# A change to a kernel

A Trainium2 kernel in raw Bass. Each change is traced through the code before it is run; then its result is given, and at the end why.

## The inputs

From the reference program:

~~~python
kernel_name = 'mk_decoder_postln_d2_seqx_r8_0c5b99'
~~~

The reference program's inputs, by name, type and shape:

~~~text
x: float32 [32, 64, 128]
ctx_1024: float32 [32, 64, 128]
L0_attn_Wq: float32 [128, 128]
L0_attn_Wk: float32 [128, 128]
L0_attn_Wv: float32 [128, 128]
L0_attn_Wo: float32 [128, 128]
L0_xattn_Wq: float32 [128, 128]
L0_xattn_Wk: float32 [128, 128]
L0_xattn_Wv: float32 [128, 128]
L0_xattn_Wp: float32 [128, 128]
L0_xattn_bp: float32 [128]
L0_xattn_ln_g: float32 [8]
L0_xattn_ln_b: float32 [8]
L0_ffn_w_gate: float32 [352, 128]
L0_ffn_w_up: float32 [352, 128]
L0_ffn_w_down: float32 [128, 352]
L1_attn_cpe1_w: float32 [128, 1, 3]
L1_attn_cpe1_b: float32 [128]
L1_attn_norm1_g: float32 [128]
L1_attn_norm1_b: float32 [128]
L1_attn_in_w: float32 [128, 128]
L1_attn_in_b: float32 [128]
L1_attn_actp_w: float32 [128, 128]
L1_attn_actp_b: float32 [128]
L1_attn_dwc_w: float32 [128, 1, 3]
L1_attn_dwc_b: float32 [128]
L1_attn_qk_w: float32 [128, 256]
L1_attn_qk_b: float32 [256]
L1_attn_lepe_w: float32 [128, 1, 3]
L1_attn_lepe_b: float32 [128]
L1_attn_out_w: float32 [128, 128]
L1_attn_out_b: float32 [128]
L1_attn_cpe2_w: float32 [128, 1, 3]
L1_attn_cpe2_b: float32 [128]
L1_attn_norm2_g: float32 [128]
L1_attn_norm2_b: float32 [128]
L1_attn_fc1_w: float32 [128, 512]
L1_attn_fc1_b: float32 [512]
L1_attn_fc2_w: float32 [512, 128]
L1_attn_fc2_b: float32 [128]
L1_xattn_Wq: float32 [128, 128]
L1_xattn_bq: float32 [128]
L1_xattn_Wk: float32 [128, 128]
L1_xattn_bk: float32 [128]
L1_xattn_Wv: float32 [128, 128]
L1_xattn_bv: float32 [128]
L1_xattn_Wo: float32 [128, 128]
L1_xattn_bo: float32 [128]
L1_ffn_W_router: float32 [128, 8]
L1_ffn_W_gate: float32 [8, 128, 256]
L1_ffn_b_gate: float32 [8, 256]
L1_ffn_W_up: float32 [8, 128, 256]
L1_ffn_b_up: float32 [8, 256]
L1_ffn_W_out: float32 [8, 256, 128]
L1_ffn_b_out: float32 [8, 128]
~~~

## The kernel

This version passes the check below. Parts that the changes do not touch are left out, as marked.

~~~python
from contextlib import ExitStack
import numpy as np
import concourse.bass as bass
from concourse import mybir
F32 = mybir.dt.float32
BF16 = mybir.dt.bfloat16
I32 = mybir.dt.int32
U32 = mybir.dt.uint32
ALU = mybir.AluOpType
ACT = mybir.ActivationFunctionType
AX = mybir.AxisListType.X
B, S, D = 32, 64, 128
H, DK = 16, 8
P = 128
# ... lines 15 to 19 left out
STREAMS = 2
PASSES = CHUNKS // STREAMS
# ... lines 22 to 24 left out
FFN, FFN_PAD, BLOCK = 352, 384, 16
KC = FFN_PAD // P
HID = 512
EXPERTS, EM = 8, 256
ABOVE_TIE = float(np.float32(1.0 - 2.0 ** -23))
MAGIC = 1.5 * 2.0 ** 22
COLS = ["x_ln_g", "x_ln_b", "cpe1_b", "n1_g", "n1_b", "in_b", "actp_b", "dwc_b", "q_b", "k_b", "lepe_b",
        "out_b", "cpe2_b", "n2_g", "n2_b", "fc2_b", "bq", "bk", "bv",
        "cpe1_w0", "cpe1_w1", "cpe1_w2", "dwc_w0", "dwc_w1", "dwc_w2", "lepe_w0", "lepe_w1", "lepe_w2",
        "cpe2_w0", "cpe2_w1", "cpe2_w2"]
COL = {n: k for k, n in enumerate(COLS)}
MATS = ["a0_q", "a0_qs", "a0_k", "a0_ks", "a0_v", "a0_o", "a1_q", "a1_k", "a1_v", "a1_o",
        "in", "actp", "q", "k", "out", "a2_q", "a2_k", "a2_v", "a2_o"]
MAT = {n: k for k, n in enumerate(MATS)}
TABLES = [("ident", P), ("rope", P), ("diag", P), ("cos_q", S), ("sin_q", S), ("cos_k", S), ("sin_k", S),
# ... lines 40 to 42 left out
    TAB[_n] = (_w, _w + _c)
    _w += _c
# ... lines 45 to 51 stand in the diff
                 "roped 1", "roped 2", "kv_sum 1", "l_den 1", "l_num 1", "att_turned 1", "out_proj 1",
                 "n_turned 2", "n_back 2", "fc1_done 1", "fc1_done 2", "fc1_done 3", "fc1_done 4", "fc2_done 1")
# ... lines 54 to 106 left out
def decoder(nc, x_in, ctx_in, mats_in, cols_in, fp4_gu_in, fp4_d_in, fc1_in, fc1b_in, fc2_in, bp_in, bo_in,
            router_in, wg_in, wu_in, eb_in, wo_in, bout_in, tables_in, cmask_in, identb_in, out):
    with ExitStack() as ctx:
        def sb(name, shape, dt=F32):
            return ctx.enter_context(nc.sbuf_tensor(name, shape, dt))
        def sem(name):
            return ctx.enter_context(nc.semaphore(name))
        cleared = []
        def placed(t, at, *shape):
            size = int(np.prod(shape))
            letters = "abc"[:len(t.shape) - 1]
            flat = t[(slice(None),) * len(t.shape)].rearrange(f"p {' '.join(letters)} -> p ({' '.join(letters)})")
            assert at + size <= flat.shape[1]
            names = "uvw"[:len(shape)]
            return flat[:, at:at + size].rearrange(f"p ({' '.join(names)}) -> p {' '.join(names)}",
                                                   **dict(zip(names, shape)))
        def signal(name):
            s = sem(name)
            cleared.append(s)
            return s
        mats = sb("mats", [P, len(MATS), P])
        cols = sb("cols", [P, len(COLS)])
        tabs = sb("tabs", [P, TABLE_W])
        cmask = sb("cmask", [P, S], BF16)
        identb = sb("identb", [P, P], BF16)
        gu_w = sb("gu_w", [P, 2 * FFN_PAD])
        d_w = sb("d_w", [P, KC, P])
        fc1 = sb("fc1", [P, HID])
        fc1b = sb("fc1b", [P, HID // P])
        fc2 = sb("fc2", [P, HID // P, P])
        bp = sb("bp", [P, P])
        bo = sb("bo", [P, P])
        router = sb("router", [P, EXPERTS])
        wg = sb("wg", [P, EXPERTS, EM])
        wu = sb("wu", [P, EXPERTS, EM])
        eb = sb("eb", [P, 2, EXPERTS * 2])
        wo = sb("wo", [P, EXPERTS * 2, P])
        bout = sb("bout", [EXPERTS, P])
        cw1 = sb("cw1", [P, 2])
        minus_half = sb("minus_half", [P, TILES])
        eps = sb("eps", [P, TILES])
        ps = ctx.enter_context(nc.psum_tensor("ps", [P, 8, 512], F32))
        def stream(k):
# ... lines 150 to 161 left out
            h.k4 = sb(name + "k4", [P, SEQ, GH, S])
            h.v2_all = sb(name + "v2", [P, SEQ * H + WINDOW - 2, DK + 1])
# ... lines 164 to 187 left out
            h.hq = sb(name + "hq", [P, 2, FFN_PAD])
# ... lines 189 to 274 left out
            h.x_here = sem(name + "x_here")
            h.c_here = sem(name + "c_here")
# ... lines 277 to 284 stand in the diff
            return mats[:, MAT[name], :]
        def tab(name):
            a, b = TAB[name]
            return tabs[:, a:b]
        def seqs(t):
            return t.rearrange("p (b n) -> p b n", n=S)
        def tile(t):
            return slice(P * t, P * t + P)
# ... lines 293 to 301 stand in the diff
        conv_mids_set = sem("conv_mids_set")
        v_zeros_set = sem("v_zeros_set")
# ... lines 304 to 311 stand in the diff
        spans = spans_of([s.num for s in cleared])
        block = ctx.enter_context(nc.Block())
        @block.sync
        def _(sp):
            def tiles(dram, c, k):
                return dram.rearrange("(c k t p) d -> c k p t d", k=STREAMS, t=TILES, p=P)[c, k]
            def load(c, k):
                sp.dma_start(streams[k].cin[:, :, :], tiles(ctx_in, c, k)).then_inc(streams[k].c_here, 16)
                sp.dma_start(streams[k].xin[:, :, :], tiles(x_in, c, k)).then_inc(streams[k].x_here, 16)
            def prefetch(c):
                for k, h in enumerate(streams):
                    sp.wait_ge(h.summed, TILES)
                    sp.sem_clear(h.c_here)
                    sp.sem_clear(h.x_here)
                    load(c, k)
            def close_pass():
                for t in through.values():
                    sp.wait_ge(t, 1)
                for span in spans:
                    sp.sem_clear(span)
# ... lines 332 to 356 stand in the diff
                for k, h in enumerate(streams):
                    sp.dma_start(tiles(out, c, k), h.x[:, :, :]).then_inc(h.stored, 16)
                open_pass()
            for k, h in enumerate(streams):
                sp.wait_ge(h.x_new, 6 * TILES)
                sp.wait_ge(h.stored, 16)
                sp.dma_start(tiles(out, PASSES - 1, k), h.x[:, :, :]).then_inc(last_stored, 16)
            sp.wait_ge(last_stored, 16 * STREAMS)
        @block.tensor
        def _(pe):
            def turn_x(h, sub, src, bank):
                yield
                for t in range(TILES):
                    if sub:
                        pe.wait_ge(h.x_new, (sub - 1) * TILES + t + 1)
                    ins = pe.transpose(h.ps[:, bank, tile(t)], src[:, t, :], ident)
                ins.then_inc(h.xt_turned, 1)
            def values(h, src, w, bank):
                for b in range(SEQ):
                    for half in range(2):
                        ins = pe.matmul(h.ps[S * half:S * half + S, bank + b // 4, tile(b % 4)],
                                        src[:, S * b:S * b + S], mat(w), start=True, stop=True)
                ins.then_inc(h.v_proj, 1)
            def attention_tiles(h, n, sub, causal, w_out, tail={}):
                base = n * TILES
                def turn_probs(t, part):
# ... lines 383 to 386 left out
                    for j in range(4):
                        ins = pe.transpose(h.ps[:, 2, tile(j)],
                                           h.probs[:, t % 2, 8 * part + 2 * j:8 * part + 2 * j + 2, :]
                                           .rearrange("p h k -> p (h k)"), ident)
# ... lines 391 to 408 left out
                for u in range(TILES + 5):
# ... lines 410 to 427 left out
                    if 0 <= u - 3 < TILES:
# ... lines 429 to 432 left out
                        pe.transpose(h.ps[:, 3, 0:P], h.heads[:, (u - 3) % 2, :], ident).then_inc(h.heads_turned, 1)
                    if 0 <= u - 1 < TILES:
                        yield from turn_probs(u - 1, 1)
                    if 0 <= u - 2 < TILES:
# ... lines 437 to 443 left out
                        for j in range(PAIRS):
                            for b in range(2):
                                v0 = (2 * t + b) * H + 2 * j
                                ins = pe.matmul(h.ps[S * b:S * b + S, 3, 18 * j:18 * j + WINDOW * (DK + 1)],
                                                h.pT[:, t % 2, j, S * b:S * b + S],
                                                h.v2_all[:, v0:v0 + WINDOW, :].rearrange("p h e -> p (h e)"),
# ... lines 450 to 453 left out
            def project_tokens(h, j, src, w, sig):
                for t in range(TILES):
                    ins = pe.matmul(h.ps[:, j, tile(t)], src[:, tile(t)], mat(w), start=True, stop=True)
# ... lines 457 to 462 stand in the diff
                yield
                pe.wait_ge(h.hln, HEADS_NORM * (2 - j))
                for t in range(TILES):
                    ins = pe.transpose(h.ps[:, j, tile(t)], h.qk[j][:, H * t:H * t + H, :].rearrange("p h d -> p (h d)"),
                                       ident)
                ins.then_inc(h.qk_turned, 1)
            def self_attention(h):
# ... lines 470 to 472 left out
                for t in range(TILES):
                    ins = pe.transpose(h.ps[:, 0, tile(t)], h.cin[:, t, :], ident)
# ... lines 475 to 477 left out
                pe.wait_ge(mats_here, 16)
# ... lines 479 to 485 left out
                pe.wait_ge(h.q_here, 1)
                values(h, h.xT, "a0_v", 0)
# ... lines 488 to 494 stand in the diff
                yield from turn_x(h, 1, h.x, 2)
                yield
                pe.wait_ge(h.xt_here, 2)
                project_tokens(h, 0, h.xT, "a1_q", h.q_proj)
# ... lines 499 to 505 stand in the diff
                    ins = pe.transpose(h.ps[:, 3, tile(t)], h.xq[:, t, :], ident)
                ins.then_inc(h.xt_turned, 1)
                for u in range(TILES + 3):
                    if 0 <= u - 2 < TILES:
# ... lines 510 to 514 left out
                        for k in range(KC):
                            ins = pe.matmul(h.ps[:, 3, 0:P], h.hT[:, t % 2, tile(k)], d_w[:, k, :], start=k == 0, stop=k == KC - 1)
                        ins.then_inc(h.projected, 1)
                    if u < TILES:
                        yield
                        pe.wait_ge(h.xt_here, 3)
                        if u == 0:
                            pe.wait_ge(fp4_w_here, 1)
                        if u >= 1:
                            pe.wait_ge(h.hidden, u)
                        for k in range(2):
                            ins = pe.matmul(h.ps[:, k, 0:FFN], h.xT[:, tile(u)], gu_w[:, FFN_PAD * k:FFN_PAD * k + FFN],
                                            start=True, stop=True)
                        ins.then_inc(h.gated, 1)
                    if 0 <= u - 1 < TILES:
# ... lines 530 to 534 left out
                        for k in range(KC):
                            ins = pe.transpose(h.ps[:, 2, tile(k)], h.hq[:, t % 2, tile(k)], ident)
                        ins.then_inc(h.hq_turned, 1)
            def turn_tokens(h, src, bank):
                for t in range(TILES):
                    ins = pe.transpose(h.ps[:, bank, tile(t)], src[:, tile(t)], ident)
# ... lines 541 to 547 left out
            def linear_block(h):
# ... lines 549 to 592 left out
                for t in range(TILES):
                    ins = pe.transpose(h.ps[:, 2, tile(t)], h.att[:, t, :], ident)
# ... lines 595 to 608 left out
                yield
                pe.wait_ge(h.block_act, BLOCK_ACT["n_here 2"])
# ... lines 611 to 616 stand in the diff
                def fc2_part(m):
                    yield
                    pe.wait_ge(h.block_act, BLOCK_ACT[f"gelu_here {m + 1}"])
                    return pe.matmul(h.ps[:, 0, 0:TOK], fc2[:, m, :], h.gel[:, m, :], start=m == 0, stop=m == HID // P - 1)
# ... lines 621 to 631 left out
                for t in range(TILES):
                    ins = pe.transpose(h.ps[:, 1, tile(t)], h.y1[:, tile(t)], ident)
# ... lines 634 to 639 left out
                yield from attention_tiles(h, 2, 4, True, "a2_o")
            def experts(h):
# ... lines 642 to 647 stand in the diff
                ins.then_inc(h.logits, 1)
                def out_part(e):
# ... lines 650 to 653 left out
                    for t in range(TILES):
                        for m in range(2):
                            ins = pe.matmul(h.ps[:, 2, tile(t)], h.ehid[:, e % 2, m, tile(t)], wo[:, 2 * e + m, :],
                                            start=m == 0, stop=m == 1)
                    ins.then_inc(h.e_out, 1)
                for n in range(2 * EXPERTS):
# ... lines 660 to 662 left out
                    for k, w in enumerate((wg, wu)):
# ... lines 664 to 666 left out
                    if n == 1:
                        yield
                        pe.wait_ge(h.ew_here, 1)
                        for t in range(TILES):
                            ins = pe.transpose(h.ps[0:EXPERTS, 3, tile(t)], h.ew[:, t, :], ident)
                        ins.then_inc(h.ew_turned, 1)
                    if n == 2:
                        yield
                        pe.wait_ge(h.ewT_here, 1)
                        for t in range(TILES):
                            ins = pe.matmul(h.ps[:, 3, tile(t)], h.ewT[:, tile(t)], bout[:, :], start=True, stop=True)
# ... lines 678 to 681 left out
            def network(h):
                yield from self_attention(h)
                yield from cross_attention(h)
                yield from ffn(h)
# ... lines 686 to 701 stand in the diff
                weave(network(streams[0]), network(streams[1]), ORDER["pe"])
                pe.drain().then_inc(through["pe"], 1)
        @block.scalar
        def _(act):
            def take_x(h, n, bank):
                yield
                act.wait_ge(h.xt_turned, n)
                act.activation(h.xT[:, :], h.ps[:, bank, 0:TOK], ACT.Copy).then_inc(h.xt_here, 1)
# ... lines 710 to 716 stand in the diff
                        ins = act.activation(
                            h.v2[rows, 4 * q:4 * q + 4, half::2, 0:DK],
                            h.ps[rows, bank + q, :].rearrange("p (b j s d) -> p b j s d", b=4, s=2, d=DK)[:, :, :, half, :],
                            ACT.Copy)
                ins.then_inc(h.v2_here, 1)
            def spread_queries(h, n):
                yield
                act.wait_ge(h.q_here, n + 1)
                for side in range(2):
                    ins = act.activation(h.q4[:, side, :], h.qT[:, :], ACT.Copy, scale=tab("side")[:, side:side + 1])
                ins.then_inc(h.q4_here, 1)
            def spread_keys(h, n):
                yield
                act.wait_ge(h.k_here, n + 1)
                for m in range(GH):
                    ins = act.activation(h.k4[:, :, m, :], seqs(h.kT[:, :]), ACT.Copy, scale=tab("member")[:, m:m + 1])
                ins.then_inc(h.k4_here, 1)
            def square_heads(h, j):
                yield
                act.wait_ge(h.hln, HEADS_NORM * (1 - j) + 3)
# ... lines 737 to 742 stand in the diff
                base = n * TILES
                def take_probs(t, part):
# ... lines 745 to 748 left out
                    act.activation(h.pT[:, t % 2, 4 * part:4 * part + 4, :].rearrange("p j q -> p (j q)"), h.ps[:, 2, :],
                                   ACT.Copy).then_inc(h.pT_here, 1)
                for u in range(TILES + 5):
                    if 0 <= u - 1 < TILES:
                        yield from take_probs(u - 1, 0)
                    if 0 <= u - 3 < TILES:
# ... lines 755 to 757 left out
                        if bias is None:
                            ins = act.activation(h.headsT[:, t % 2, :], h.ps[:, 3, 0:P], ACT.Copy)
# ... lines 760 to 770 left out
            def self_attention(h):
                yield
                act.wait_ge(h.ct_turned, 1)
                act.activation(h.cT[:, :], h.ps[:, 0, 0:TOK], ACT.Copy).then_inc(h.ct_here, 1)
# ... lines 775 to 781 left out
            def cross_attention(h):
                yield from take_x(h, 2, 2)
                yield from take_values(h, 1, 2)
                yield from square_heads(h, 0)
# ... lines 786 to 792 stand in the diff
                        yield
                        act.wait_ge(h.gated, u + 1)
# ... lines 795 to 797 left out
                    if 0 <= u - 1 < TILES:
# ... lines 799 to 803 left out
                        act.activation(h.hT[:, t % 2, :], h.ps[:, 2, 0:FFN_PAD], ACT.Copy).then_inc(h.hT_here, 1)
            def linear_block(h):
                yield
                act.wait_ge(h.xt_turned, 4)
                act.wait_ge(conv_mids_set, 1)
                act.activation(h.a0[:, :], h.ps[:, 0, 0:TOK], ACT.Identity, scale=cw1[:, 0:1], bias=col("cpe1_b")).then_inc(h.block_act, 1)
                act.activation(h.xT[:, :], h.ps[:, 0, 0:TOK], ACT.Copy).then_inc(h.xt_here, 1)
                yield
                act.wait_ge(h.block_pe, BLOCK_PE["n_back 1"])
                act.activation(h.xn[:, :], h.ps[:, 2, 0:TOK], ACT.Identity, scale=col("n1_g"), bias=col("n1_b")).then_inc(h.block_act, 1)
                yield
                act.wait_ge(h.block_pe, BLOCK_PE["in_proj 1"])
                act.activation(h.y0[:, :], h.ps[:, 3, 0:TOK], ACT.Identity, bias=col("in_b")).then_inc(h.block_act, 1)
                yield
                act.wait_ge(h.block_act, BLOCK_ACT["y_here 1"])
                act.activation(h.y1[:, :], h.y0[:, :], ACT.Identity, scale=col("dwc_w1"), bias=col("dwc_b")).then_inc(h.block_act, 1)
                yield
                act.wait_ge(h.block_pe, BLOCK_PE["act_proj 1"])
                act.activation(h.act_res[:, :], h.ps[:, 0, 0:TOK], ACT.Silu, bias=col("actp_b")).then_inc(h.block_act, 1)
# ... lines 823 to 825 left out
                for which, bank, bias, dst, e in (("lk_proj 1", 1, "k_b", h.l_k, h.e_k), ("lq_proj 1", 2, "q_b", h.l_q, h.e_q)):
                    yield
                    act.wait_ge(h.block_pe, BLOCK_PE[which])
                    act.activation(dst[:, :], h.ps[:, bank, 0:TOK], ACT.Relu, bias=col(bias))
                    act.activation(e[:, :], h.ps[:, bank, 0:TOK], ACT.Exp, bias=col(bias)).then_inc(h.block_act, 1)
                yield
                act.wait_ge(h.block_pe, BLOCK_PE["v_turned 1"])
                for half in range(2):
                    rows = slice(S * half, S * half + S)
                    ins = act.activation(h.vz[rows, :, half, :], h.ps[rows, 3, 0:TOK].rearrange("p (t e) -> p t e", e=P), ACT.Copy)
# ... lines 836 to 838 left out
                act.activation(h.lep[:, :], h.xi[:, :], ACT.Identity, scale=col("lepe_w1"), bias=col("lepe_b")).then_inc(h.block_act, 1)
                yield
                act.wait_ge(h.block_pe, BLOCK_PE["roped 1"])
                act.activation(h.k_rope[:, :, :].rearrange("p t e -> p (t e)"), h.ps[:, 0, 0:TOK], ACT.Copy).then_inc(h.block_act, 1)
                yield
                act.wait_ge(h.block_pe, BLOCK_PE["roped 2"])
                act.activation(h.q_rope[:, :], h.ps[:, 1, 0:TOK], ACT.Copy).then_inc(h.block_act, 1)
                yield
                act.wait_ge(h.block_dve, BLOCK_DVE["x2_here 1"])
                act.activation(h.a0[:, :], h.a1[:, :], ACT.Identity, scale=cw1[:, 1:2], bias=col("cpe2_b")).then_inc(h.block_act, 1)
                yield from take_values(h, 2, 2)
                yield
                act.wait_ge(h.block_pe, BLOCK_PE["n_back 2"])
# ... lines 852 to 857 stand in the diff
            def causal_cross_attention(h):
                yield from take_x(h, 5, 3)
                yield from spread_queries(h, 2)
                yield from attention_tiles(h, 2, col("bv"))
# ... lines 862 to 867 stand in the diff
                    yield
                    act.wait_ge(h.e_proj, n + 1)
                    if n >= 2:
                        act.wait_ge(h.e_hid, n - 1)
                    act.activation(h.esg[:, n % 2, :], h.ps[:, 0, 0:TOK], ACT.Silu, bias=eb[:, 0, n:n + 1]).then_inc(h.e_silu, 1)
                    if n == 1:
                        yield
                        act.wait_ge(h.ew_turned, 1)
                        act.activation(h.ewT[:, :], h.ps[0:EXPERTS, 3, 0:TOK], ACT.Copy).then_inc(h.ewT_here, 1)
            def network(h):
                yield from self_attention(h)
                yield from cross_attention(h)
                yield from ffn(h)
# ... lines 881 to 893 stand in the diff
                weave(network(streams[0]), network(streams[1]), ORDER["act"])
                act.drain().then_inc(through["act"], 1)
        @block.vector
        def _(dve):
            def quantize(h, src, dst, blocks, sig, count):
                n = blocks * BLOCK
                v, e = h.qv[:, 0:n], h.qe[:, 0:n]
                v3 = v.rearrange("p (b k) -> p b k", k=BLOCK)
                m, rc = h.qmax[:, 0:blocks], h.qrcp[:, 0:blocks]
                def over(t):
                    return t.rearrange("p (b o) -> p b o", o=1).to_broadcast([P, blocks, BLOCK])
                dve.tensor_reduce(m, src, AX, ALU.max, apply_absolute_value=True).then_inc(sig, 1)
# ... lines 906 to 913 left out
                dve.scalar_tensor_tensor(v3, src, ABOVE_TIE, over(rc), ALU.mult, ALU.mult).then_inc(sig, 1)
# ... lines 915 to 922 left out
                dve.tensor_tensor(v, v, e, ALU.add).then_inc(sig, 1)
# ... lines 924 to 928 left out
                return dve.tensor_tensor(dst, v3, over(m), ALU.mult)
            def sum_norm(h, sub, t, y, res):
# ... lines 931 to 934 left out
                dve.tensor_tensor(h.r[:, t % 2, :], y, res, ALU.add).then_inc(h.summed, 1)
# ... lines 936 to 946 left out
            def attention_tiles(h, n, sub, res, tail={}):
                base = n * TILES
                for u in range(TILES + 5):
# ... lines 950 to 971 left out
                    if 0 <= u - 2 < TILES:
# ... lines 973 to 977 left out
                        dve.reciprocal(inv, m3[:, :, DK:DK + 1]).then_inc(h.den_here, 1)
                        yield
                        dve.wait_ge(h.den_here, base + t + 1)
                        dve.tensor_tensor(h.heads[:, t % 2, :].rearrange("p (h d) -> p h d", d=DK), m3[:, :, 0:DK],
                                          inv.to_broadcast([P, H, DK]), ALU.mult).then_inc(h.heads_here, 1)
                    if u - TILES in tail:
                        yield from tail[u - TILES](h)
            def rotated(h, j, sig, dst, here, bank, which):
# ... lines 986 to 995 left out
                dve.tensor_tensor(dst[:, :], h.t_cos[:, :], h.t_sin[:, :], ALU.add).then_inc(here, 1)
# ... lines 997 to 1002 left out
            def heads_norm(h, j):
                c = HEADS_NORM * (1 - j)
                G = TILES * H
                src = h.ps[:, j, 0:TOK].rearrange("p (h d) -> p h d", d=DK)
                def over(t):
                    return t.rearrange("p (h o) -> p h o", o=1).to_broadcast([P, G, DK])
                def newton(c):
# ... lines 1010 to 1017 left out
                    dve.scalar_tensor_tensor(h.qky, h.qkt, 1.5, h.qky, ALU.add, ALU.mult).then_inc(h.hln, 1)
                def centre(h):
# ... lines 1020 to 1024 left out
                    dve.tensor_reduce(h.qks, src, AX, ALU.add).then_inc(h.hln, 1)
                    yield
                    dve.wait_ge(h.hln, c + 1)
                    dve.tensor_scalar(h.qks, h.qks, 1.0 / DK, None, ALU.mult).then_inc(h.hln, 1)
                    yield
                    dve.wait_ge(h.hln, c + 2)
                    dve.tensor_tensor(h.qk[j], src, over(h.qks), ALU.subtract).then_inc(h.hln, 1)
                def invert(h):
                    yield
                    dve.wait_ge(h.squared, 2 - j)
                    dve.tensor_reduce(h.qkv, h.qk2[j], AX, ALU.add).then_inc(h.hln, 1)
                    yield
                    dve.wait_ge(h.hln, c + 4)
                    dve.tensor_scalar(h.qkv, h.qkv, 1.0 / DK, EPS, ALU.mult, ALU.add).then_inc(h.hln, 1)
# ... lines 1039 to 1043 left out
                    dve.tensor_scalar(h.qky.bitcast(I32), h.qkt.bitcast(I32), -1.0, float(0x5F3759DF),
                                      ALU.mult, ALU.add).then_inc(h.hln, 1)
# ... lines 1046 to 1057 left out
            def quantize_x(h, half):
# ... lines 1059 to 1064 left out
                ins = yield from quantize(h, h.x[:, tiles, :].rearrange("p t (b k) -> p (t b) k", k=BLOCK),
                                          h.xq[:, tiles, :].rearrange("p t (b k) -> p (t b) k", k=BLOCK),
                                          TOK // 2 // BLOCK, h.fq, 8 * half)
                ins.then_inc(h.ffn_x, 1)
            def ffn(h):
                yield
                yield from quantize_x(h, 1)
                for u in range(TILES + 3):
# ... lines 1073 to 1078 left out
                    if u < TILES:
# ... lines 1080 to 1084 left out
                        dve.tensor_tensor(h.hq[:, t % 2, 0:FFN], h.sg[:, t % 2, :], h.ps[:, 1, 0:FFN], ALU.mult).then_inc(h.hidden, 1)
# ... lines 1086 to 1090 left out
                            dve.wait_ge(h.ffn_x, 2)
                        h3 = h.hq[:, t % 2, 0:FFN].rearrange("p (b k) -> p b k", k=BLOCK)
# ... lines 1093 to 1103 stand in the diff
            def taps(h, n, dst, src, w):
                yield
                dve.wait_ge(h.block_act, BLOCK_ACT[f"conv_mid {n + 1}"])
                dve.scalar_tensor_tensor(seqs(dst)[:, :, 1:S], seqs(src)[:, :, 0:S - 1], col(w + "_w0"),
                                         seqs(dst)[:, :, 1:S], ALU.mult, ALU.add).then_inc(h.block_dve, 1)
                yield
                dve.wait_ge(h.block_dve, BLOCK_DVE[f"conv_left {n + 1}"])
                dve.scalar_tensor_tensor(seqs(dst)[:, :, 0:S - 1], seqs(src)[:, :, 1:S], col(w + "_w2"),
                                         seqs(dst)[:, :, 0:S - 1], ALU.mult, ALU.add).then_inc(h.block_dve, 1)
# ... lines 1113 to 1128 left out
                                            ALU.subtract, ALU.mult)
                ins.then_inc(h.block_dve, 1)
# ... lines 1131 to 1136 stand in the diff
                yield
                dve.wait_ge(h.block_act, BLOCK_ACT["elu_parts 1"])
                dve.scalar_tensor_tensor(h.l_k[:, :], h.e_k[:, :], 1.0, h.l_k[:, :], ALU.min, ALU.add).then_inc(h.block_dve, 1)
                yield
                dve.wait_ge(h.block_act, BLOCK_ACT["elu_parts 2"])
                dve.scalar_tensor_tensor(h.l_q[:, :], h.e_q[:, :], 1.0, h.l_q[:, :], ALU.min, ALU.add).then_inc(h.block_dve, 1)
                yield
                dve.wait_ge(h.block_dve, BLOCK_DVE["lqk_here 1"])
                dve.tensor_reduce(h.ksum[:, :], seqs(h.l_k[:, :]), AX, ALU.add).then_inc(h.block_dve, 1)
# ... lines 1146 to 1160 left out
                dve.tensor_scalar(h.zden[:, :], h.ps[:, 0, 0:TILES * H], 1e-6, None, ALU.add).then_inc(h.block_dve, 1)
# ... lines 1162 to 1167 left out
                dve.tensor_tensor(
                    h.att[:, :, :].rearrange("p t (h d) -> p (t h) d", d=DK), h.ps[:, 1, 0:TOK].rearrange("p (g d) -> p g d", d=DK),
                    h.zden[:, :].rearrange("p (g o) -> p g o", o=1).to_broadcast([P, TILES * H, DK]), ALU.mult
# ... lines 1171 to 1174 left out
                dve.tensor_tensor(h.lep[:, :], h.ps[:, 2, 0:TOK], h.lep[:, :], ALU.add).then_inc(h.block_dve, 1)
# ... lines 1176 to 1181 left out
                dve.scalar_tensor_tensor(h.a1[:, :], h.ps[:, 3, 0:TOK], col("out_b"), h.a0[:, :], ALU.add, ALU.add).then_inc(h.block_dve, 1)
                yield
                dve.wait_ge(h.k_proj, 3)
                dve.tensor_scalar(h.kT[:, :], h.ps[:, 1, 0:TOK], col("bk"), None, ALU.add).then_inc(h.k_here, 1)
# ... lines 1186 to 1189 left out
                dve.scalar_tensor_tensor(h.y1[:, :], h.ps[:, 0, 0:TOK], col("fc2_b"), h.a0[:, :], ALU.add, ALU.add).then_inc(h.block_dve, 1)
# ... lines 1191 to 1197 left out
            def causal_cross_attention(h):
                yield
                dve.wait_ge(h.q_proj, 3)
                dve.tensor_scalar(h.qT[:, :], h.ps[:, 0, 0:TOK], col("bq"), float(DK) ** -0.5, ALU.add, ALU.mult).then_inc(h.q_here, 1)
                yield from attention_tiles(h, 2, 4, h.resid)
            def experts(h):
# ... lines 1204 to 1248 left out
                def add_expert(e):
                    yield
                    dve.wait_ge(h.e_out, e + 1)
                    for t in range(TILES):
                        dve.wait_ge(h.e_acc, TILES * e + t + 1)
                        dve.scalar_tensor_tensor(h.acc[:, t, :], h.ps[:, 2, tile(t)], h.ew[:, t, e:e + 1], h.acc[:, t, :],
                                                 ALU.mult, ALU.add).then_inc(h.e_acc, 1)
                for n in range(2 * EXPERTS):
# ... lines 1257 to 1260 left out
                    dve.scalar_tensor_tensor(h.ehid[:, (n // 2) % 2, n % 2, :], h.ps[:, 1, 0:TOK], eb[:, 1, n:n + 1],
                                             h.esg[:, n % 2, :], ALU.add, ALU.mult).then_inc(h.e_hid, 1)
# ... lines 1263 to 1266 left out
                    if n == 2:
                        yield
                        dve.wait_ge(h.bias_mix, 1)
                        for t in range(TILES):
                            dve.tensor_tensor(h.acc[:, t, :], h.ps[:, 3, tile(t)], h.x[:, t, :], ALU.add).then_inc(h.e_acc, 1)
# ... lines 1272 to 1286 left out
            def network(h):
                yield from self_attention(h)
                yield from cross_attention(h)
                yield from ffn(h)
# ... lines 1291 to 1310 stand in the diff
                weave(network(streams[0]), network(streams[1]), ORDER["dve"])
                dve.drain().then_inc(through["dve"], 1)
        @block.gpsimd
        def _(pool):
            def rstd(h, sub, t):
# ... lines 1316 to 1318 left out
                pool.tensor_tensor(h.rs[:, t % 2:t % 2 + 1], h.mv[:, t % 2, 1:2], eps[:, 0:1], ALU.add).then_inc(h.eps_added, 1)
# ... lines 1320 to 1323 left out
            def block_rstd(h, n):
                yield
                pool.wait_ge(h.block_dve, BLOCK_DVE[f"n_mean {n + 1}"])
                pool.tensor_tensor(h.nrs[:, :].rearrange("p (t o) -> p t o", o=1), h.nmv[:, :, 1:2],
                                   eps[:, :].rearrange("p (t o) -> p t o", o=1), ALU.add).then_inc(h.block_pool, 1)
                yield
                pool.wait_ge(h.block_pool, BLOCK_POOL[f"n_eps {n + 1}"])
# ... lines 1331 to 1336 stand in the diff
                                   bias[:, :].rearrange("p (o d) -> p o d", o=1).to_broadcast([P, TILES, P]),
                                   ALU.add).then_inc(h.resid_here, 1)
# ... lines 1339 to 1341 left out
            def network(h):
                yield from norms(h, 0)
                yield from residual(h, 1, bp)
# ... lines 1345 to 1349 left out
                yield from residual(h, 4, bo)
                yield from norms(h, 4)
                yield from norms(h, 5)
# ... lines 1353 to 1361 stand in the diff
                weave(network(streams[0]), network(streams[1]), ORDER["pool"])
                pool.drain().then_inc(through["pool"], 1)
def _tables():
    c = np.arange(P)
    t = {"ident": np.eye(P)}
# ... lines 1367 to 1372 left out
    t["diag"] = c[:, None] // DK == c[None, :] // DK
    angle = np.arange(S)[None, :] * (10000.0 ** (-(c % DK // 2) * (2.0 / DK)))[:, None]
    sign = np.where(c % 2 == 0, -1.0, 1.0)[:, None]
    t["cos_k"], t["sin_k"] = np.cos(angle), sign * np.sin(angle)
    t["cos_q"], t["sin_q"] = t["cos_k"] / np.sqrt(DK), t["sin_k"] / np.sqrt(DK)
    t["head"] = c[:, None] // DK == np.arange(H)[None, :]
    t["member"] = c[:, None] // DK % GH == np.arange(GH)[None, :]
    t["side"] = c[:, None] // (DK * GH) % 2 == np.arange(2)[None, :]
# ... lines 1381 to 1384 left out
def kernel(**inputs):
# ... lines 1386 to 1390 left out
    mats = {"a0_q": a[l0 + "Wq"].T, "a0_qs": a[l0 + "Wq"][swap].T, "a0_k": a[l0 + "Wk"].T, "a0_ks": a[l0 + "Wk"][swap].T,
# ... lines 1392 to 1396 left out
    col = {"x_ln_g": np.tile(a["L0_xattn_ln_g"], H), "x_ln_b": np.tile(a["L0_xattn_ln_b"], H),
# ... lines 1398 to 1434 left out
~~~

## The check

Each version is built for the chip and then run in the instruction-level simulator with its race detector on. The run must end, and the outputs must be finite and agree with the reference within bounds. A version can fail by a data race, a semaphore race, a deadlock, NaN or inf, wrong values, a read of memory that it has not written, or a refusal by the build. The simulator fills memory that was never written with NaN and refuses most reads of bytes that still belong to an earlier tile.

## Change 1, to the kernel above

~~~diff
--- before.py
+++ after.py
@@ -45,7 +45,7 @@
 TABLE_W = _w
 WINDOW = 12
 HEADS_NORM = 17
-LATE = 11
+MATS_FIRST = 6
 def steps(*names):
     return {n: k + 1 for k, n in enumerate(names)}
 BLOCK_PE = steps("n_turned 1", "n_back 1", "in_proj 1", "act_proj 1", "lk_proj 1", "lq_proj 1", "v_turned 1",
@@ -277,8 +277,8 @@
             return h
         QW = 2 * KC * P
         streams = [stream(k) for k in range(STREAMS)]
-        fp4_gu = placed(streams[1].k4, 0, 2 * KC, P)
-        fp4_d = placed(streams[1].k4, 2 * KC * P, FFN_PAD)
+        fp4_gu = sb("fp4_gu", [P, 2 * KC * P])
+        fp4_d = sb("fp4_d", [P, FFN_PAD])
         def col(name):
             return cols[:, COL[name]:COL[name] + 1]
         def mat(name):
@@ -293,9 +293,13 @@
         ident = tab("ident")
         mats_here = sem("mats_here")
         tabs_here = sem("tabs_here")
+        cols_here = sem("cols_here")
+        more_mats_here = sem("more_mats_here")
         mask_here = sem("mask_here")
         fp4_here = sem("fp4_here")
-        late_here = sem("late_here")
+        biases_here = sem("biases_here")
+        fc_here = sem("fc_here")
+        experts_here = sem("experts_here")
         last_stored = sem("last_stored")
         zeros_set = sem("zeros_set")
         v_ones_set = sem("v_ones_set")
@@ -304,8 +308,8 @@
         consts_set = sem("consts_set")
         once = sem("once")
         fp4_w_ready = sem("fp4_w_ready")
-        fp4_w_turned = sem("fp4_w_turned")
-        fp4_w_here = sem("fp4_w_here")
+        fp4_w_turned = signal("fp4_w_turned")
+        fp4_w_here = signal("fp4_w_here")
         ENGINES = ("pe", "act", "dve", "pool")
         through = {e: signal("through_" + e) for e in ENGINES}
         opened = {e: sem("opened_" + e) for e in ENGINES}
@@ -332,25 +336,26 @@
             def open_pass():
                 for t in opened.values():
                     sp.sem_inc(t, 1)
-            sp.dma_start(tabs[:, :], tables_in).then_inc(tabs_here, 16)
-            sp.dma_start(cols[:, :], cols_in).then_inc(tabs_here, 16)
-            sp.dma_start(fp4_gu, fp4_gu_in).then_inc(fp4_here, 16)
-            sp.dma_start(fp4_d, fp4_d_in).then_inc(fp4_here, 16)
-            sp.dma_start(identb[:, :], identb_in).then_inc(tabs_here, 16)
-            for k in range(STREAMS):
-                load(0, k)
-            sp.dma_start(mats[:, :, :], mats_in).then_inc(mats_here, 16)
-            sp.dma_start(cmask[:, :], cmask_in).then_inc(mask_here, 16)
-            late = ((bp[:, :], bp_in.partition_broadcast(P)), (bo[:, :], bo_in.partition_broadcast(P)),
-                    (fc1[:, :], fc1_in), (fc1b[:, :], fc1b_in), (fc2[:, :, :], fc2_in),
-                    (router[:, :], router_in), (wg[:, :, :], wg_in), (wu[:, :, :], wu_in),
-                    (eb[:, :, :], eb_in), (wo[:, :, :], wo_in), (bout[:, :], bout_in))
-            assert len(late) == LATE
-            for dst, src in late:
-                sp.dma_start(dst, src).then_inc(late_here, 16)
+            open_pass()
             for h in streams:
                 sp.sem_inc(h.stored, 16)
-            open_pass()
+            sp.dma_start(fp4_gu[:, :], fp4_gu_in.rearrange("p c n -> p (c n)")).then_inc(fp4_here, 16)
+            sp.dma_start(tabs[:, :], tables_in).then_inc(tabs_here, 16)
+            load(0, 0)
+            sp.dma_start(mats[:, 0:MATS_FIRST, :], mats_in[:, 0:MATS_FIRST, :]).then_inc(mats_here, 16)
+            sp.dma_start(fp4_d[:, :], fp4_d_in).then_inc(fp4_here, 16)
+            load(0, 1)
+            sp.dma_start(identb[:, :], identb_in).then_inc(mask_here, 16)
+            sp.dma_start(cmask[:, :], cmask_in).then_inc(mask_here, 16)
+            sp.dma_start(cols[:, :], cols_in).then_inc(cols_here, 16)
+            sp.dma_start(mats[:, MATS_FIRST:, :], mats_in[:, MATS_FIRST:, :]).then_inc(more_mats_here, 16)
+            sp.dma_start(bp[:, :], bp_in.partition_broadcast(P)).then_inc(biases_here, 16)
+            sp.dma_start(bo[:, :], bo_in.partition_broadcast(P)).then_inc(biases_here, 16)
+            for dst, src in ((fc1[:, :], fc1_in), (fc1b[:, :], fc1b_in), (fc2[:, :, :], fc2_in)):
+                sp.dma_start(dst, src).then_inc(fc_here, 16)
+            for dst, src in ((router[:, :], router_in), (eb[:, :, :], eb_in), (wg[:, :, :], wg_in), (wu[:, :, :], wu_in),
+                             (wo[:, :, :], wo_in), (bout[:, :], bout_in)):
+                sp.dma_start(dst, src).then_inc(experts_here, 16)
             with sp.Fori(0, PASSES - 1) as c:
                 prefetch(c + 1)
                 close_pass()
@@ -457,6 +462,7 @@
                 ins.then_inc(sig, 1)
             def keys_ahead(h):
                 yield
+                pe.wait_ge(more_mats_here, 16)
                 pe.wait_ge(h.shifted, TILES)
                 project_tokens(h, 1, h.cT, "a1_k", h.k_proj)
             def turn_heads(h, j):
@@ -488,7 +494,8 @@
                 yield
                 pe.wait_ge(h.k_here, 1)
                 pe.wait_ge(zeros_set, STREAMS)
-                pe.wait_ge(v_ones_set, 1)
+                pe.wait_ge(v_ones_set, 2 * STREAMS)
+                pe.wait_ge(mask_here, 32)
                 yield from attention_tiles(h, 0, 0, True, "a0_o", {1: keys_ahead})
                 yield from turn_heads(h, 1)
             def cross_attention(h):
@@ -499,7 +506,16 @@
                 values(h, h.cT, "a1_v", 2)
                 yield from turn_heads(h, 0)
                 yield from attention_tiles(h, 1, 1, False, "a1_o")
+            def turn_fp4_weights(h):
+                pe.wait_ge(fp4_w_ready, 1)
+                for c in range(2 * KC):
+                    pe.transpose(h.ps[:, c // 4, tile(c % 4)], fp4_gu[:, tile(c)], ident)
+                for c in range(KC):
+                    ins = pe.transpose(h.ps[:, 2, tile(c)], fp4_d[:, tile(c)], ident)
+                ins.then_inc(fp4_w_turned, 1)
             def ffn(h):
+                if h is streams[0]:
+                    turn_fp4_weights(h)
                 yield
                 pe.wait_ge(h.ffn_x, 2)
                 for t in range(TILES):
@@ -611,6 +627,8 @@
                 pe.wait_ge(h.v2_here, 3)
                 def fc1_part(m):
                     yield
+                    if m == 0:
+                        pe.wait_ge(fc_here, 48)
                     if m >= 2:
                         pe.wait_ge(h.block_act, BLOCK_ACT[f"gelu_here {m - 1}"])
                     pe.matmul(h.ps[:, 2 + m % 2, 0:TOK], fc1[:, tile(m)], h.xn[:, :], start=True, stop=True).then_inc(h.block_pe, 1)
@@ -642,6 +660,7 @@
                 yield from turn_x(h, 5, h.x, 2)
                 yield
                 pe.wait_ge(h.xt_here, 6)
+                pe.wait_ge(experts_here, 96)
                 for t in range(TILES):
                     ins = pe.matmul(h.ps[:, 2, EXPERTS * t:EXPERTS * t + EXPERTS], h.xT[:, tile(t)], router[:, :],
                                     start=True, stop=True)
@@ -686,16 +705,7 @@
                 yield from linear_block(h)
                 yield from causal_cross_attention(h)
                 yield from experts(h)
-            pe.wait_ge(tabs_here, 48)
-            pe.wait_ge(fp4_w_ready, 1)
-            for c in range(2 * KC):
-                pe.transpose(ps[:, c // 4, tile(c % 4)], fp4_gu[:, c, :], ident)
-            for c in range(KC):
-                ins = pe.transpose(ps[:, 2, tile(c)], fp4_d[:, tile(c)], ident)
-            ins.then_inc(fp4_w_turned, 1)
-            pe.wait_ge(fp4_w_here, 1)
-            pe.wait_ge(mask_here, 16)
-            pe.wait_ge(late_here, 16 * LATE)
+            pe.wait_ge(tabs_here, 16)
             with pe.Fori(0, PASSES):
                 pe.wait_ge(opened["pe"], 1)
                 pe.sem_clear(opened["pe"])
@@ -710,7 +720,7 @@
             def take_values(h, n, bank):
                 yield
                 act.wait_ge(h.v_proj, n + 1)
-                act.wait_ge(v_ones_set, 1)
+                act.wait_ge(v_ones_set, 2 * STREAMS)
                 for half in range(2):
                     rows = slice(S * half, S * half + S)
                     for q in range(XBANK):
@@ -737,6 +747,7 @@
                 act.activation(h.qk2[j], h.qk[j], ACT.Square).then_inc(h.squared, 1)
             def gain_heads(h, j, dst, sig):
                 yield
+                act.wait_ge(cols_here, 16)
                 act.wait_ge(h.qk_turned, 2 - j)
                 act.activation(dst[:, :], h.ps[:, j, 0:TOK], ACT.Identity, scale=col("x_ln_g"), bias=col("x_ln_b")).then_inc(sig, 1)
             def attention_tiles(h, n, bias=None, tail={}):
@@ -786,7 +797,15 @@
                 yield from gain_heads(h, 0, h.qT, h.q_here)
                 yield from spread_queries(h, 1)
                 yield from attention_tiles(h, 1)
+            def take_fp4_weights(h):
+                act.wait_ge(fp4_w_turned, 1)
+                act.activation(gu_w[:, 0:4 * P], h.ps[:, 0, :], ACT.Copy)
+                act.activation(gu_w[:, 4 * P:6 * P], h.ps[:, 1, 0:2 * P], ACT.Copy)
+                act.activation(d_w[:, :, :], h.ps[:, 2, 0:KC * P].rearrange("p (c n) -> p c n", n=P),
+                               ACT.Copy).then_inc(fp4_w_here, 1)
             def ffn(h):
+                if h is streams[0]:
+                    take_fp4_weights(h)
                 yield from take_x(h, 3, 3)
                 for u in range(TILES + 3):
                     if u < TILES:
@@ -852,6 +871,8 @@
                 act.activation(h.xn[:, :], h.ps[:, 1, 0:TOK], ACT.Identity, scale=col("n2_g"), bias=col("n2_b")).then_inc(h.block_act, 1)
                 for m in range(HID // P):
                     yield
+                    if m == 0:
+                        act.wait_ge(fc_here, 48)
                     act.wait_ge(h.block_pe, BLOCK_PE[f"fc1_done {m + 1}"])
                     act.activation(h.gel[:, m, :], h.ps[:, 2 + m % 2, 0:TOK], ACT.Gelu, bias=fc1b[:, m:m + 1]).then_inc(h.block_act, 1)
                 yield from spread_keys(h, 2)
@@ -862,6 +883,7 @@
             def experts(h):
                 yield from take_x(h, 6, 2)
                 yield
+                act.wait_ge(experts_here, 96)
                 act.wait_ge(h.rt, 2)
                 act.activation(h.lg[:, :, :], h.lg[:, :, :], ACT.Exp).then_inc(h.r_exp, 1)
                 for n in range(2 * EXPERTS):
@@ -881,13 +903,7 @@
                 yield from linear_block(h)
                 yield from causal_cross_attention(h)
                 yield from experts(h)
-            act.wait_ge(tabs_here, 48)
-            act.wait_ge(fp4_w_turned, 1)
-            act.activation(gu_w[:, 0:4 * P], ps[:, 0, :], ACT.Copy)
-            act.activation(gu_w[:, 4 * P:6 * P], ps[:, 1, 0:2 * P], ACT.Copy)
-            act.activation(d_w[:, :, :], ps[:, 2, 0:KC * P].rearrange("p (c n) -> p c n", n=P),
-                           ACT.Copy).then_inc(fp4_w_here, 1)
-            act.wait_ge(late_here, 16 * LATE)
+            act.wait_ge(tabs_here, 16)
             with act.Fori(0, PASSES):
                 act.wait_ge(opened["act"], 1)
                 act.sem_clear(opened["act"])
@@ -1093,11 +1109,12 @@
                         ins = yield from quantize(h, h3, h3, FFN // BLOCK, h.fq, 8 * (t + 2))
                         ins.then_inc(h.hq_here, 1)
             def ffn_weights(h):
-                gu3 = fp4_gu.rearrange("p c (b k) -> p (c b) k", k=BLOCK)
+                gu3 = fp4_gu[:, :].rearrange("p (b k) -> p b k", k=BLOCK)
                 ins = yield from quantize(h, gu3, gu3, 2 * KC * P // BLOCK, once, 0)
                 ins.then_inc(once, 1)
                 dve.wait_ge(once, 9)
-                d3 = fp4_d.rearrange("p (b k) -> p b k", k=BLOCK)
+                dve.wait_ge(fp4_here, 32)
+                d3 = fp4_d[:, :].rearrange("p (b k) -> p b k", k=BLOCK)
                 ins = yield from quantize(h, d3, d3, FFN_PAD // BLOCK, once, 9)
                 ins.then_inc(fp4_w_ready, 1)
                 dve.wait_ge(fp4_w_ready, 1)
@@ -1131,6 +1148,7 @@
             def linear_block(h):
                 yield
                 dve.wait_ge(h.xt_here, 4)
+                dve.wait_ge(experts_here, 96)
                 yield from taps(h, 0, h.a0[:, :], h.xT[:, :], "cpe1")
                 yield from norm_tokens(h, 0, 1)
                 yield from taps(h, 1, h.y1[:, :], h.y0[:, :], "dwc")
@@ -1291,20 +1309,9 @@
                 yield from linear_block(h)
                 yield from causal_cross_attention(h)
                 yield from experts(h)
-            for h in streams:
-                dve.memset(h.hq[:, :, :], 0.0)
-                dve.memset(h.v2_all[:, :, :], 0.0).then_inc(v_zeros_set, 1)
-            dve.wait_ge(v_zeros_set, 2)
-            for h in streams:
-                dve.memset(h.v2[0:S, :, 0::2, DK:DK + 1], 1.0)
-                ins = dve.memset(h.v2[S:P, :, 1::2, DK:DK + 1], 1.0)
-            ins.then_inc(v_ones_set, 1)
-            dve.wait_ge(tabs_here, 48)
-            dve.tensor_scalar(cw1[:, 0:1], col("cpe1_w1"), 1.0, None, ALU.add)
-            dve.tensor_scalar(cw1[:, 1:2], col("cpe2_w1"), 1.0, None, ALU.add).then_inc(conv_mids_set, 1)
-            dve.wait_ge(fp4_here, 32)
+            dve.wait_ge(fp4_here, 16)
             at_once(ffn_weights(streams[0]))
-            dve.wait_ge(late_here, 16 * LATE)
+            dve.wait_ge(tabs_here, 16)
             with dve.Fori(0, PASSES):
                 dve.wait_ge(opened["dve"], 1)
                 dve.sem_clear(opened["dve"])
@@ -1331,6 +1338,7 @@
                 pool.tensor_tensor(h.nrs[:, :], h.nrs[:, :], minus_half[:, :], ALU.pow).then_inc(h.block_pool, 1)
             def residual(h, sub, bias):
                 yield
+                pool.wait_ge(biases_here, 32)
                 for t in range(TILES):
                     pool.wait_ge(h.x_new, (sub - 1) * TILES + t + 1)
                 pool.tensor_tensor(h.resid[:, :, :], h.x[:, :, :],
@@ -1353,9 +1361,20 @@
             pool.memset(minus_half[:, :], -0.5).then_inc(consts_set, 1)
             pool.memset(eps[:, :], EPS).then_inc(consts_set, 1)
             for h in streams:
+                pool.memset(h.v2_all[:, :, :], 0.0).then_inc(v_zeros_set, 1)
+            pool.wait_ge(v_zeros_set, 2)
+            for k, h in enumerate(streams):
+                pool.memset(h.v2[0:S, :, 0::2, DK:DK + 1], 1.0).then_inc(v_ones_set, 1)
+                pool.wait_ge(v_ones_set, 2 * k + 1)
+                pool.memset(h.v2[S:P, :, 1::2, DK:DK + 1], 1.0).then_inc(v_ones_set, 1)
+                pool.wait_ge(v_ones_set, 2 * k + 2)
+            for h in streams:
+                pool.memset(h.hq[:, :, :], 0.0)
                 pool.memset(h.vz[:, :, :, :], 0.0).then_inc(zeros_set, 1)
+            pool.wait_ge(cols_here, 16)
+            pool.tensor_scalar(cw1[:, 0:1], col("cpe1_w1"), 1.0, None, ALU.add)
+            pool.tensor_scalar(cw1[:, 1:2], col("cpe2_w1"), 1.0, None, ALU.add).then_inc(conv_mids_set, 1)
             pool.wait_ge(consts_set, 2)
-            pool.wait_ge(late_here, 16 * LATE)
             with pool.Fori(0, PASSES):
                 pool.wait_ge(opened["pool"], 1)
                 pool.sem_clear(opened["pool"])
~~~

### Trace

1. The hunks, in order.
- `LATE` goes; `MATS_FIRST = 6` arrives.
- `fp4_gu` (768 fp32 per partition) and `fp4_d` (384) become own SBUF tensors instead of views of `streams[1].k4`.
- New semaphores `cols_here`, `more_mats_here`, `biases_here`, `fc_here`, `experts_here`; `late_here` goes.
- `fp4_w_turned` and `fp4_w_here` become `signal`s, so they are cleared between passes.
- SP: `open_pass()` and the `stored` increments move first; loads are reordered, and `mats` is split.
- PE: waits for `more_mats_here`, `mask_here` 32, `v_ones_set` 4, `fc_here` 48, `experts_here` 96; the weight turn moves into stream 0's `ffn`, banks 0 to 2.
- ACT: matching waits; the weight copies into `gu_w` and `d_w` move into stream 0's `ffn`.
- DVE: the memsets and `cw1` leave; the preamble waits `fp4_here` 16, and 32 is waited between the two quantizations.
- Pool: takes the memsets and `cw1`; `residual` waits `biases_here` 32.

2. Shapes and space. The DMA uses `fp4_gu_in.rearrange("p c n -> p (c n)")`; the old destination was `(2 * KC, P)` = 6 × 128 = 768, so the flat tensor matches. `rearrange("p (b k) -> p b k", k=BLOCK)` gives 48 blocks, matching `2 * KC * P // BLOCK`. PE slices `fp4_gu[:, tile(c)]`, c = 0..5, end at 768. Growth is 4608 bytes per partition; most allocations are left out, so no total can be formed.

3. Split of `mats`. Indices 0 to 5 are `a0_q` to `a0_o`. `self_attention` uses those under `mats_here` 16. The first later matrix is `a1_k` in `keys_ahead`, behind `pe.wait_ge(more_mats_here, 16)`; PE's later uses follow that wait in each stream's order.

4. `cols`. Who orders its readers? `gain_heads` on ACT waits `cols_here` 16. Pool waits it before `cw1`, whose increment meets ACT's `conv_mids_set` wait in `linear_block`. DVE's `taps` reads `col` after `conv_mid`, which ACT signals later than its own `cols_here` wait. The chain holds in the printed lines.

5. Memsets on Pool. `v2_all` zeros: two increments, and `v_zeros_set` 2 is their full total. For k = 0 the ones write raises `v_ones_set` to 1, Pool waits 1, then 2; for k = 1 it goes to 3 and 4. Each increment is separated by a wait, so values have one meaning. PE and ACT wait 4. The `hq` memsets carry no increment, but each Q7 core takes its share of instructions in order and the `vz` increment needs all eight cores; stream 1's `vz` brings `zeros_set` to 2, which PE awaits before attention, far ahead of any `hq` use. All targets are SBUF, so Pool may write them.

6. Turn of the weights per pass. Could the turn overwrite banks 0 to 2 still being read? The last probabilities reach `pT` through bank 2 and PE waits for them before the value matmuls; scores must have been read earlier to produce probabilities. The exact bank of the score matmuls and of the output projection is in left-out lines. ACT copies behind `fp4_w_turned`, and PE's first gate matmul waits `fp4_w_here`, so banks 0 and 1 are emptied before `gated` overwrites them. ACT is FIFO, hence one increment on the last copy covers three.

7. Second pass. `fp4_gu` and `fp4_d` are no longer overlaid on `k4`, so the quantized data survives. `fp4_w_ready` is not cleared and stays 1. `fp4_w_turned` and `fp4_w_here` return to 0 after every engine's drain reaches `through`, and rise again. Stream 1's PE wait needs stream 0's turn ahead of it in the weave; `ORDER` is left out.

8. Full-total DMA waits. `mask_here`: 2 DMAs, waited at 32. `biases_here`: 2, at 32. `fc_here`: 3, at 48. `experts_here`: 6, at 96. `tabs_here`, `mats_here`, `more_mats_here`, `cols_here`: one DMA each, at 16. These are sound.

9. `fp4_here` is different. SP issues `sp.dma_start(fp4_gu[:, :], ...).then_inc(fp4_here, 16)` and later `sp.dma_start(fp4_d[:, :], fp4_d_in).then_inc(fp4_here, 16)`. Does SP wait for anything in between? It issues `tabs`, `load(0, 0)` and the first `mats` part, with no wait. Both increments may thus be in flight together. DVE runs `dve.wait_ge(fp4_here, 16)` and then `quantize` of `gu3`.

10. Which increments can meet 16? Either all of `fp4_gu`'s, all of `fp4_d`'s, or a mixture, for example 10 engines of the first plus 6 of the second. The Trainium skill's DMA page says that completion is not FIFO per issuing engine, and warns that with two DMAs in flight on one semaphore a wait for the first's count can pass on the second's early completions. Issue order therefore does not identify the 16. The old code waited 32 before any quantization, where both had landed.

11. Is it closed later? `dve.wait_ge(fp4_here, 32)` stands after `dve.wait_ge(once, 9)`, which follows the first quantization that already reads and overwrites `fp4_gu`. It protects `fp4_d` only. No other wait on DVE precedes the `gu3` read: the `tabs_here` wait comes after `at_once(...)`. If the DMA is late, `fp4_gu` is read unwritten, and the in-place result is overwritten by it; the ambiguous wait is the cause.

12. Ranking. The ambiguous `fp4_here` 16 wait exists on every schedule as an unordered pair of increments, and it is met in DVE's preamble before any pass work. The `ORDER` question and hidden PSUM uses are unproven. The forecast is that the check stops on a semaphore race at `fp4_here`.

Verdict before the run: it fails with a semaphore race (chance of passing: 10 in 100).

### Result

The version failed with a semaphore race.

~~~text
SemaphoreRace: DVE (I-2719) waits for semaphore $229 fp4_here >= 16, which can be met by SP (I-58) (incremented it to 16) and also by SP (I-63) (incremented it to 32): on hardware the wait may pass after either.
~~~

## Trying a fix

Steps 9 to 11 found this: I-58 and I-63 are likely the fp4_gu and fp4_d loads, totals 16 and 32 on $229. The gu3 wait needs a semaphore with one DMA. Counting fp4_d on mask_here, at full total 48, keeps the early start and adds no semaphore.

~~~diff
--- before.py
+++ after.py
@@ -344,5 +344,5 @@
             load(0, 0)
             sp.dma_start(mats[:, 0:MATS_FIRST, :], mats_in[:, 0:MATS_FIRST, :]).then_inc(mats_here, 16)
-            sp.dma_start(fp4_d[:, :], fp4_d_in).then_inc(fp4_here, 16)
+            sp.dma_start(fp4_d[:, :], fp4_d_in).then_inc(mask_here, 16)
             load(0, 1)
             sp.dma_start(identb[:, :], identb_in).then_inc(mask_here, 16)
@@ -496,5 +496,5 @@
                 pe.wait_ge(zeros_set, STREAMS)
                 pe.wait_ge(v_ones_set, 2 * STREAMS)
-                pe.wait_ge(mask_here, 32)
+                pe.wait_ge(mask_here, 48)
                 yield from attention_tiles(h, 0, 0, True, "a0_o", {1: keys_ahead})
                 yield from turn_heads(h, 1)
@@ -1114,5 +1114,5 @@
                 ins.then_inc(once, 1)
                 dve.wait_ge(once, 9)
-                dve.wait_ge(fp4_here, 32)
+                dve.wait_ge(mask_here, 48)
                 d3 = fp4_d[:, :].rearrange("p (b k) -> p b k", k=BLOCK)
                 ins = yield from quantize(h, d3, d3, FFN_PAD // BLOCK, once, 9)
~~~

Only the fp4_gu load now raises fp4_here, so 16 has one meaning. mask_here collects three DMAs, and PE and DVE both wait for its full 48, with no clear and no new space. A left-out wait on mask_here would be a new fault, but is unlikely. The larger risk is a second fault hidden so far: the weight turn in banks 0 to 2 precedes the ffn_x wait, and ORDER is not printed. Chance of passing: 77 in 100.

The patched version passed the check.

The pass confirms that `fp4_here` at 16 now means the `fp4_gu` load; the patch was not run on a chip. The fault is cured and the early start kept, with more order than needed: DVE's second quantization also waits for `identb` and `cmask`, and PE's attention for `fp4_d`. A semaphore for `fp4_d` alone would avoid both. "The gu3 wait needs a semaphore with one DMA" is too strict: waiting for 32 there would also do. That a left-out `mask_here` wait is unlikely was a guess at unprinted lines.

## Why change 1 failed

The deciding rule is in the Trainium skill's DMA page: completion is not FIFO per issuing engine, and a wait on a shared semaphore can pass on a later DMA's early completions. Before the change, DVE's preamble waited for `fp4_here` at its full total of 32 ahead of both quantizations. A chip could be harmed as well: DVE could read `fp4_gu` before it lands, and late data could overwrite the quantized result (not run).

The trace in hindsight. The forecast was right; steps 9 to 11 decided it.

Recounted: 10 + 6 = 16; 768 + 384 = 1152 values, 4608 bytes; 48 blocks; totals 32, 32, 48 and 96 in step 8. In the patched version the total of `mask_here` is 48, from three DMAs.

Steps 6 and 7 left the hidden PSUM uses and `ORDER` open, and step 2 the space total. The patched version keeps those lines and passed, so in the simulator none of them fails; for a chip they remain not run.

To carry over. When a wait on a semaphore that several DMAs increment counts only some of them, check each increment that it does not count. It must be ordered after the wait or after the increments that the wait counts; if it is ordered after neither, the count does not say which DMA landed.
